# A change to a kernel

A Trainium2 kernel in raw Bass. Each change is traced through the code before it is run; then its result is given, and at the end why.

## The inputs

The reference program's inputs, by name, type and shape:

~~~text
x: float32 [2, 128, 2048]
ctx_4096: float32 [2, 2048, 2048]
L0_xattn_x1_scale: float32 [1]
L0_xattn_x1_zp: float32 [1]
L0_xattn_x2_scale: float32 [1]
L0_xattn_x2_zp: float32 [1]
L0_attn_weight: float32 [2048, 2048]
L0_attn_mask: int32 [2048, 2048]
L0_ffn_gate_t: int32 [7168, 2048]
L0_ffn_up_t: int32 [7168, 2048]
L0_ffn_down_t: int32 [2048, 7168]
L0_ffn_gate_s: float32 [7168]
L0_ffn_up_s: float32 [7168]
L0_ffn_down_s: float32 [2048]
~~~

## The kernel

This version passes the check below.

~~~python
from contextlib import ExitStack
import concourse.bass as bass
from concourse import mybir
P = 128
D = 2048
B = 2
KT = D // P
FF = 7168
FT = FF // P
BANK = 512
NB = D // BANK
BLK = 32
NBLK = D // BLK
RAW = 8
CONV = 4
EPS = 1e-5
ROUND = 2.0 ** 23
QMAX = 255.0
XSCALE = 2.0 ** 10
ALU = mybir.AluOpType
ACT = mybir.ActivationFunctionType
F32 = mybir.dt.float32
F32R = mybir.dt.float32r
F16 = mybir.dt.float16
I32 = mybir.dt.int32
U8 = mybir.dt.uint8
AXX = mybir.AxisListType.X
CTX_TILES = B * KT
ATT_TILES = 2 * KT
GU_TILES = 2 * FT
EARLY = 4
LATE = 1
SPLIT = range(2, 15)
CHUNKS = FT // 4
DOWN_TILES = NB * CHUNKS
def perceiver_layer(nc, x, ctx, x1_scale, x1_zp, x2_scale, x2_zp, w_t, mask_t, gate, up, down,
                    gate_s, up_s, down_s, out):
    with ExitStack() as es:
        def sb(name, shape, dt):
            return es.enter_context(nc.sbuf_tensor(name, shape, dt))
        def sem(name):
            return es.enter_context(nc.semaphore(name))
        raw = sb("raw", [P, RAW, D], F32)
        conv = sb("conv", [P, CONV, D], F16)
        X = sb("X", [P, B, D], F32)
        L = sb("L", [P, B, D], F32)
        xt16 = sb("xt16", [P, KT * 2 * B * P], F16)
        q1t = xt16[:, :].rearrange("p (b k s r) -> p b k s r", b=B, k=KT, s=2)
        xnt = xt16[:, :].rearrange("p (k s r) -> p k s r", k=KT, s=2)
        xt32 = sb("xt32", [P, KT, B * P], F32)
        ident = sb("ident", [P, P], F32)
        gate_lo, up_lo, gate_sum, up_sum, silu, h32 = (xt32[:, 2 * n:2 * n + 2, :] for n in range(6))
        gs = sb("gs", [P, FT], F32)
        us = sb("us", [P, FT], F32)
        blk_tot = sb("blk_tot", [P, KT * 2], F32)
        blk_on_t = sb("blk_on_t", [P, 2, BLK], F32)
        blk_on = sb("blk_on", [P, NBLK], F32)
        stats = sb("stats", [P, B, NB * 6], F32)
        small = sb("small", [P, 48], F32)
        with ExitStack() as scope:
            q8 = scope.enter_context(nc.sbuf_tensor("q8", [P, CONV + B, D], U8))
            ctx8 = [q8[:, s, :] for s in range(CONV)]
            x8 = [q8[:, CONV + b, :] for b in range(B)]
        with ExitStack() as scope:
            w_hi, w_lo = (scope.enter_context(nc.sbuf_tensor(name, [P, 2, D], F32R)) for name in ("w_hi", "w_lo"))
            xt_hi, xt_lo = (scope.enter_context(nc.sbuf_tensor(name, [P, len(SPLIT), B * P], F32R))
                            for name in ("xt_hi", "xt_lo"))
        hid = sb("hid", [P, FT, 2, B * P], F16)
        def col(n):
            return small[:, n:n + 1]
        s1, z1, s2, z2, r1, r2, zc2, dz2, s12, cdz, gmax, umax, gall, uall, fscale, finv, epsc, tmpc = map(col, range(18))
        mean_var = [small[:, 20 + 2 * b:22 + 2 * b] for b in range(B)]
        std = [col(24 + b) for b in range(B)]
        rstd = [col(26 + b) for b in range(B)]
        newt = [col(28 + b) for b in range(B)]
        shift = col(32)
        rowsum = [col(30 + b) for b in range(B)]
        bank = [es.enter_context(nc.psum_tensor(f"bank{n}", [P, BANK], F32)) for n in range(8)]
        scalars_in = sem("scalars_in")
        x_in = [sem(f"x_in{b}") for b in range(B)]
        scales_in = sem("scales_in")
        down_s_in = sem("down_s_in")
        raw_in = [sem(f"raw_in{s}") for s in range(RAW)]
        out_done_early = sem("out_done_early")
        out_done_last = sem("out_done_last")
        ident_ready = sem("ident_ready")
        step = sem("step")
        const_ready = sem("const_ready")
        var_ready = sem("var_ready")
        std_ready = sem("std_ready")
        norm_ready = sem("norm_ready")
        act_norm_ready = sem("act_norm_ready")
        shift_ready = sem("shift_ready")
        q_affine = sem("q_affine")
        q_ready = sem("q_ready")
        transposed = sem("transposed")
        hi_ready = sem("hi_ready")
        lo_ready = sem("lo_ready")
        fp32_ready = sem("fp32_ready")
        ctx_quantised = sem("ctx_quantised")
        conv_ready = sem("conv_ready")
        early_ready = sem("early_ready")
        conv_used = sem("conv_used")
        sum_done = sem("sum_done")
        mask_read = sem("mask_read")
        mask_step = sem("mask_step")
        weight_ready = sem("weight_ready")
        w_hi_ready = sem("w_hi_ready")
        w_lo_ready = sem("w_lo_ready")
        x_hi_ready = sem("x_hi_ready")
        weight_used = sem("weight_used")
        max_ready = sem("max_ready")
        max_all = sem("max_all")
        scale_ready = sem("scale_ready")
        gate_done = sem("gate_done")
        up_done = sem("up_done")
        gate_lo_ready = sem("gate_lo_ready")
        up_lo_ready = sem("up_lo_ready")
        gate_sum_ready = sem("gate_sum_ready")
        up_sum_ready = sem("up_sum_ready")
        silu_ready = sem("silu_ready")
        prod_ready = sem("prod_ready")
        high_ready = sem("high_ready")
        hidden_ready = sem("hidden_ready")
        down_ready = sem("down_ready")
        down_used = sem("down_used")
        down_row0 = sem("down_row0")
        scaled_sum = sem("scaled_sum")
        out_ready = sem("out_ready")
        down_scale = L[:, 0, :]
        def q1t_at(b, j, h):
            return (bank[4 + j][:, :].rearrange("p (m r) -> p m r", m=4), q1t[:, b, 4 * j:4 * j + 4, h, :])
        def xnt_at(b, j, h):
            return (bank[4 * b + j][:, :].rearrange("p (m r) -> p m r", m=4),
                    xnt[:, 4 * j:4 * j + 4, h, b * P:(b + 1) * P])
        block = es.enter_context(nc.Block())
        @block.sync
        def _(sp):
            sp.dma_start(X[:, 0, :], x[0]).then_inc(x_in[0], 16)
            for dst, src in ((s1, x1_scale), (z1, x1_zp), (s2, x2_scale), (z2, x2_zp)):
                sp.dma_start(dst, src.partition_broadcast(P)).then_inc(scalars_in, 16)
            sp.dma_start(X[:, 1, :], x[1]).then_inc(x_in[1], 16)
            def ctx_round(i, first):
                for s in range(RAW):
                    if not first:
                        sp.wait_ge(ctx_quantised, (i - 1) * RAW + s + 1)
                    sp.dma_start(raw[:, s, :], ctx[i * RAW + s]).then_inc(raw_in[s], 16)
            ctx_round(0, True)
            with sp.Fori(1, CTX_TILES // RAW) as i:
                ctx_round(i, False)
            def load_mask(k, s):
                sp.dma_start(raw[:, s, :].bitcast(I32), mask_t[k]).then_inc(raw_in[s], 16)
            def load_weights(k, s):
                sp.dma_start(raw[:, s, :], w_t[k]).then_inc(raw_in[s], 16)
            def load_mask_again(k, s):
                sp.wait_ge(mask_read, k - 3)
                load_mask(k, s)
            def load_weights_again(k, s, first):
                sp.wait_ge(*((weight_used, k - 3) if first else (w_lo_ready, k * 2 - 2 * (3 + SPLIT.start))))
                load_weights(k, s)
            for load, k, s in ((load_mask, 0, 0), (load_mask, 1, 2), (load_weights, 0, 1), (load_mask, 2, 4),
                               (load_weights, 1, 3), (load_mask, 3, 6), (load_weights, 2, 5)):
                sp.wait_ge(ctx_quantised, CTX_TILES - RAW + s + 1)
                load(k, s)
            load_mask_again(4, 0)
            sp.wait_ge(ctx_quantised, CTX_TILES)
            load_weights(3, 7)
            for k in range(4, 8):
                load_mask_again(k + 1, 2 * ((k + 1) % 4))
                load_weights_again(k, 2 * (k % 4) + 1, k - 4 < SPLIT.start)
            with sp.Fori(2, KT // 4 - 1) as i:
                for m in range(4):
                    load_mask_again(i * 4 + (m + 1), 2 * ((m + 1) % 4))
                    load_weights_again(i * 4 + m, 2 * m + 1, False)
            for k in range(KT - 4, KT):
                if k + 1 < KT:
                    load_mask_again(k + 1, 2 * ((k + 1) % 4))
                load_weights_again(k, 2 * (k % 4) + 1, False)
            sp.dma_start(gs[:, :], gate_s).then_inc(scales_in, 16)
            sp.dma_start(us[:, :], up_s).then_inc(scales_in, 16)
            def gu_round(i, first):
                for s in range(RAW):
                    f = i * (RAW // 2) + s // 2
                    if not first:
                        sp.wait_ge(conv_ready, (i - 1) * RAW + (CTX_TILES - EARLY) + s + 1)
                    else:
                        k = KT - RAW // 2 + s // 2
                        if s % 2 == 0:
                            sp.wait_ge(mask_read, k + 1)
                        elif k in SPLIT:
                            sp.wait_ge(w_lo_ready, 2 * (k - SPLIT.start + 1))
                        else:
                            sp.wait_ge(weight_used, k + 1)
                    src = gate[f] if s % 2 == 0 else up[f]
                    sp.dma_start(raw[:, s, :].bitcast(I32), src).then_inc(raw_in[s], 16)
            gu_round(0, True)
            for s in range(RAW):
                f = (RAW + s) // 2
                if s < EARLY:
                    sp.wait_ge(early_ready, s + 1)
                else:
                    sp.wait_ge(conv_ready, CTX_TILES - EARLY + s + 1)
                src = gate[f] if s % 2 == 0 else up[f]
                sp.dma_start(raw[:, s, :].bitcast(I32), src).then_inc(raw_in[s], 16)
            with sp.Fori(2, GU_TILES // RAW) as i:
                gu_round(i, False)
            def down_round(i, first):
                for s in range(RAW):
                    if first:
                        sp.wait_ge(conv_ready, CTX_TILES + GU_TILES - EARLY - RAW + s + 1)
                    else:
                        sp.wait_ge(down_ready, (i - 1) * RAW + s + 1)
                    sp.dma_start(raw[:, s, :].bitcast(I32), down[i * RAW + s]).then_inc(raw_in[s], 16)
            down_round(0, True)
            with sp.Fori(1, DOWN_TILES // RAW) as i:
                down_round(i, False)
            for b in range(B):
                sp.wait_ge(out_ready, (NB - 1) * B + b + 1)
                q = NB - 1
                sp.dma_start(out[b, :, q * BANK:(q + 1) * BANK],
                             X[:, b, q * BANK:(q + 1) * BANK]).then_inc(out_done_last, 16)
            sp.wait_ge(out_done_early, 16 * (NB - 1) * B)
            sp.wait_ge(out_done_last, 16 * B)
        @block.gpsimd
        def _(pool):
            nc.gpsimd.memset(ident[:, :], 0.0).then_inc(ident_ready, 1)
            pool.wait_ge(ident_ready, 1)
            nc.gpsimd.affine_select(out=ident[:, :], in_=ident[:, :], compare_op=ALU.not_equal, fill=1.0,
                                    base=0, pattern=[[-1, P]], channel_multiplier=1).then_inc(ident_ready, 1)
            pool.wait_ge(max_ready, 2)
            nc.gpsimd.partition_all_reduce(small[:, 12:14], small[:, 10:12], P,
                                           bass.bass_isa.ReduceOp.max).then_inc(max_all, 1)
            pool.wait_ge(transposed, 4 * 6)
            pool.dma_start(down_scale, down_s.partition_broadcast(P)).then_inc(down_s_in, 16)
            for q in range(NB - 1):
                for b in range(B):
                    pool.wait_ge(out_ready, q * B + b + 1)
                    pool.dma_start(out[b, :, q * BANK:(q + 1) * BANK],
                                   X[:, b, q * BANK:(q + 1) * BANK]).then_inc(out_done_early, 16)
        @block.tensor
        def _(pe):
            pe.wait_ge(ident_ready, 2)
            norms = [[(norm_ready, j + 1) for j in range(NB)],
                     [(norm_ready, 5), (norm_ready, 6), (act_norm_ready, 1), (act_norm_ready, 2)],
                     [(norm_ready, 6 + j + 1) for j in range(NB)],
                     [(norm_ready, 10 + j + 1) for j in range(NB)]]
            def transposes(b, lo_bank, n=None):
                for j in range(NB):
                    if n is not None:
                        pe.wait_ge(*norms[n][j])
                    for m in range(4):
                        k = 4 * j + m
                        last = nc.tensor.transpose(bank[lo_bank + j][:, m * P:(m + 1) * P],
                                                   L[:, b, k * P:(k + 1) * P], ident[:, :])
                    last.then_inc(transposed, 1)
            def stage1_bank(b, k, slot, j, start, stop):
                for h in range(2):
                    last = nc.tensor.matmul(bank[4 * b + j][:, :], q1t[:, b, k, h, :],
                                            conv[:, slot, j * BANK:(j + 1) * BANK],
                                            start=start and h == 0, stop=stop and h == 1)
                return last
            def stage1_tile(b, k, slot, start):
                for j in range(NB):
                    last = stage1_bank(b, k, slot, j, start, False)
                last.then_inc(conv_used, 1)
            def stage1(b, between):
                c = b * KT
                pe.wait_ge(conv_ready, c + 1)
                stage1_tile(b, 0, c % CONV, True)
                with pe.Fori(0, 2) as i:
                    for m in range(1, 1 + CONV):
                        pe.wait_ge(conv_ready, i * CONV + (c + m + 1))
                        stage1_tile(b, i * CONV + m, (c + m) % CONV, False)
                between()
                for k in range(1 + 2 * CONV, KT - LATE):
                    pe.wait_ge(conv_ready, c + k + 1)
                    stage1_tile(b, k, (c + k) % CONV, False)
                for j in range(NB):
                    for k in range(KT - LATE, KT):
                        if j == 0:
                            pe.wait_ge(conv_ready, c + k + 1)
                        last = stage1_bank(b, k, (c + k) % CONV, j, False, k == KT - 1)
                        if j == NB - 1:
                            last.then_inc(conv_used, 1)
                        elif k == KT - 1:
                            last.then_inc(sum_done, 1)
            def transpose_q1():
                pe.wait_ge(q_ready, 2)
                transposes(1, 4)
            pe.wait_ge(q_ready, 1)
            transposes(0, 4)
            pe.wait_ge(lo_ready, 4)
            stage1(0, transpose_q1)
            pe.wait_ge(lo_ready, 8)
            stage1(1, lambda: transposes(0, 0, 0))
            def stage2_bank(k, b, j):
                out, rows, cols = bank[4 * b + j][:, :], slice(b * P, (b + 1) * P), slice(j * BANK, (j + 1) * BANK)
                if k in SPLIT:
                    for xs, ws in ((xt_hi, w_hi), (xt_lo, w_hi), (xt_hi, w_lo)):
                        last = nc.tensor.matmul(out, xs[:, k - SPLIT.start, rows], ws[:, k % 2, cols],
                                                start=False, stop=False)
                    return last
                return nc.tensor.matmul(out, xt32[:, k, rows], raw[:, (2 * k + 1) % RAW, cols],
                                        start=k == 0, stop=k == KT - 1)
            def weights_are_there(k, h):
                if k in SPLIT:
                    pe.wait_ge(w_lo_ready, 2 * (k - SPLIT.start) + h + 1)
                else:
                    pe.wait_ge(weight_ready, NB + 2 * k - 1 + h)
            def stage2_row_tile(k, b):
                for j in range(NB):
                    if b == 0 and k > 0 and j % 2 == 0:
                        weights_are_there(k, j // 2)
                    last = stage2_bank(k, b, j)
                    if k == KT - 1:
                        last.then_inc(sum_done, 1)
                return last
            pe.wait_ge(fp32_ready, 4)
            for j in range(NB):
                if j == NB - 1:
                    transposes(1, 4, 1)
                pe.wait_ge(weight_ready, j + 1)
                stage2_bank(0, 0, j)
            pe.wait_ge(fp32_ready, 8)
            stage2_row_tile(0, 1).then_inc(weight_used, 1)
            for k in range(1, KT - 2):
                for b in range(B):
                    last = stage2_row_tile(k, b)
                last.then_inc(weight_used, 1)
            stage2_row_tile(KT - 2, 0)
            stage2_row_tile(KT - 1, 0)
            for j in range(NB):
                for k in (KT - 2, KT - 1):
                    last = stage2_bank(k, 1, j)
                    if j == NB - 1:
                        last.then_inc(weight_used, 1)
                    elif k == KT - 1:
                        last.then_inc(sum_done, 1)
            transposes(0, 0, 2)
            def gate_up_part(j, g, rows):
                for k in range(KT):
                    last = nc.tensor.matmul(bank[2 * j + g][:, :].rearrange("p (h r) -> p h r", h=2)[:, :, rows],
                                            conv[:, (2 * j + g) % CONV, k * P:(k + 1) * P],
                                            xnt[:, k, :, rows],
                                            start=k == 0 and rows.start == 0, stop=k == KT - 1,
                                            skip_group_check=rows.stop - rows.start < B * P)
                return last
            def gate_up(f, j, free):
                for g, done in enumerate((gate_done, up_done)):
                    pe.wait_ge(conv_ready, 2 * f + (CTX_TILES - EARLY + g + 1))
                    if free:
                        pe.wait_ge(gate_sum_ready if g == 0 else up_sum_ready, f - 3)
                    gate_up_part(j, g, slice(0, B * P)).then_inc(done, 1)
            row0, row1 = slice(0, P), slice(P, 2 * P)
            pe.wait_ge(lo_ready, 12)
            for n in range(3):
                pe.wait_ge(early_ready, n + 1)
                gate_up_part(n // 2, n % 2, row0)
            transposes(1, 4, 3)
            pe.wait_ge(early_ready, 4)
            gate_up_part(1, 1, row0)
            pe.wait_ge(lo_ready, 16)
            for n in range(4):
                gate_up_part(n // 2, n % 2, row1).then_inc(gate_done if n % 2 == 0 else up_done, 1)
            for j in range(2, 4):
                gate_up(j, j, False)
            with pe.Fori(1, FT // 4) as i:
                for j in range(4):
                    gate_up(i * 4 + j, j, True)
            def down_chunk(q, c, n, slot, start, stop):
                pe.wait_ge(down_ready, n + 1)
                for b in range(B):
                    for m in range(4):
                        for h in range(2):
                            last = nc.tensor.matmul(bank[2 * q + b][:, :],
                                                    hid[:, c * 4 + m, h, b * P:(b + 1) * P],
                                                    conv[:, slot, m * BANK:(m + 1) * BANK],
                                                    start=start and m == 0 and h == 0,
                                                    stop=stop and m == 3 and h == 1)
                    if stop and b == 0:
                        last.then_inc(down_row0, 1)
                last.then_inc(down_used, 1)
            pe.wait_ge(hidden_ready, FT - 3)
            for q in range(NB):
                n0 = q * CHUNKS
                down_chunk(q, 0, n0, n0 % CONV, True, False)
                with pe.Fori(0, (CHUNKS - 2) // CONV) as i:
                    for m in range(1, 1 + CONV):
                        down_chunk(q, i * CONV + m, i * CONV + (n0 + m), (n0 + m) % CONV, False, False)
                pe.wait_ge(hidden_ready, FT)
                down_chunk(q, CHUNKS - 1, n0 + CHUNKS - 1, (n0 + CHUNKS - 1) % CONV, False, True)
        @block.scalar
        def _(act):
            def root(n, b):
                act.wait_ge(var_ready, n + 1)
                nc.scalar.activation(std[b], newt[b], ACT.Sqrt).then_inc(std_ready, 1)
            def quantise_affine(b):
                act.wait_ge(q_affine, 2 * b + 1)
                nc.scalar.activation(x8[b], L[:, b, :], ACT.Identity, bias=z1, scale=r1).then_inc(q_affine, 1)
            def high_halves(n, at, b):
                for j in range(NB):
                    act.wait_ge(transposed, n + j + 1)
                    src, to = at(b, j, 0)
                    nc.scalar.activation(to, src, ACT.Copy).then_inc(hi_ready, 1)
            def context_round(i, first=False):
                for s in range(RAW):
                    act.wait_ge(raw_in[s], i * 16 + 16)
                    if not (first and s < CONV):
                        act.wait_ge(conv_ready, i * RAW + (s - CONV + 1))
                    nc.scalar.activation(ctx8[s % CONV], raw[:, s, :], ACT.Identity, bias=z2,
                                         scale=r2).then_inc(ctx_quantised, 1)
            act.wait_ge(const_ready, 1)
            root(0, 0)
            quantise_affine(0)
            high_halves(0, q1t_at, 0)
            context_round(0, True)
            root(1, 1)
            quantise_affine(1)
            context_round(1)
            high_halves(4, q1t_at, 1)
            context_round(2)
            root(2, 0)
            context_round(3)
            def fp32_copies(n, b):
                for j in range(NB):
                    act.wait_ge(transposed, n + j + 1)
                    nc.scalar.activation(xt32[:, 4 * j:4 * j + 4, b * P:(b + 1) * P],
                                         bank[4 * b + j][:, :].rearrange("p (m r) -> p m r", m=4),
                                         ACT.Copy).then_inc(fp32_ready, 1)
            def mask_sum(k, round, m):
                act.wait_ge(raw_in[2 * m], round * 16 + 16 * (1 + CTX_TILES // RAW))
                for c in range(2):
                    cols = slice(c * D // 2, (c + 1) * D // 2)
                    last = nc.scalar.activation(raw[:, 2 * m, cols], raw[:, 2 * m, cols].bitcast(I32), ACT.Copy,
                                                accum_out=blk_tot[:, bass.ds(k * 2 + c, 1)])
                last.then_inc(mask_read, 1)
            fp32_copies(8, 0)
            mask_sum(0, 0, 0)
            mask_sum(1, 0, 1)
            root(3, 1)
            act.wait_ge(shift_ready, 1)
            for j in range(NB // 2, NB):
                nc.scalar.activation(L[:, 1, j * BANK:(j + 1) * BANK], X[:, 1, j * BANK:(j + 1) * BANK],
                                     ACT.Identity, bias=shift, scale=rstd[1]).then_inc(act_norm_ready, 1)
            fp32_copies(12, 1)
            def x_high(lo, hi):
                nc.scalar.activation(xt_hi[:, lo - SPLIT.start:hi - SPLIT.start, :], xt32[:, lo:hi, :],
                                     ACT.Copy).then_inc(x_hi_ready, 1)
            def weights_high(k, m, first):
                for h in range(2):
                    half = slice(h * D // 2, (h + 1) * D // 2)
                    act.wait_ge(weight_ready, k * 2 + (NB - 1 + h))
                    if h == 0 and not first:
                        act.wait_ge(weight_used, k - 1)
                    nc.scalar.activation(w_hi[:, m % 2, half], raw[:, 2 * m + 1, half], ACT.Copy).then_inc(w_hi_ready, 1)
            act.wait_ge(fp32_ready, 8)
            x_high(SPLIT.start, 8)
            mask_sum(2, 0, 2)
            for k in range(2, 4):
                mask_sum(k + 1, (k + 1) // 4, (k + 1) % 4)
                weights_high(k, k % 4, True)
            x_high(8, SPLIT.stop)
            with act.Fori(1, KT // 4 - 1) as i:
                for m in range(4):
                    mask_sum(i * 4 + (m + 1), i + (m + 1) // 4, (m + 1) % 4)
                    weights_high(i * 4 + m, m, False)
            for k in range(KT - 4, KT):
                if k + 1 < KT:
                    mask_sum(k + 1, (k + 1) // 4, (k + 1) % 4)
                if k in SPLIT:
                    weights_high(k, k % 4, False)
            def early_tile(n):
                act.wait_ge(raw_in[n], 16 * (1 + (CTX_TILES + ATT_TILES) // RAW))
                nc.scalar.activation(conv[:, n, :], raw[:, n, :].bitcast(I32), ACT.Copy).then_inc(early_ready, 1)
            early_tile(0)
            early_tile(1)
            root(4, 0)
            high_halves(16, xnt_at, 0)
            early_tile(2)
            early_tile(3)
            root(5, 1)
            high_halves(20, xnt_at, 1)
            def hidden_act(f, j, free):
                scale = bass.ds(f, 1)
                act.wait_ge(gate_done, f + 1)
                if free:
                    act.wait_ge(gate_sum_ready, f - 1)
                    act.wait_ge(up_sum_ready, f - 1)
                nc.scalar.activation(gate_lo[:, j % 2, :], bank[2 * j][:, B * P:], ACT.Copy).then_inc(gate_lo_ready, 1)
                act.wait_ge(up_done, f + 1)
                nc.scalar.activation(up_lo[:, j % 2, :], bank[2 * j + 1][:, B * P:], ACT.Copy,
                                     scale=us[:, scale]).then_inc(up_lo_ready, 1)
                act.wait_ge(gate_sum_ready, f + 1)
                if free:
                    act.wait_ge(prod_ready, f - 1)
                nc.scalar.activation(silu[:, j % 2, :], gate_sum[:, j % 2, :], ACT.Silu,
                                     scale=gs[:, scale]).then_inc(silu_ready, 1)
            act.wait_ge(scale_ready, 1)
            for j in range(4):
                hidden_act(j, j, j >= 2)
            with act.Fori(1, FT // 4 - 1) as i:
                for j in range(4):
                    hidden_act(i * 4 + j, j, True)
            for j in range(3):
                hidden_act(FT - 4 + j, j, True)
            def down_tile(i, s, first):
                act.wait_ge(raw_in[s], i * 16 + 16 * (1 + (CTX_TILES + ATT_TILES + GU_TILES) // RAW))
                if first and s < CONV:
                    act.wait_ge(gate_done if s % 2 == 0 else up_done, FT - 1 + s // 2)
                else:
                    act.wait_ge(down_used, i * RAW + (s - CONV + 1))
                nc.scalar.activation(conv[:, s % CONV, :], raw[:, s, :].bitcast(I32),
                                     ACT.Copy).then_inc(down_ready, 1)
            down_tile(0, 0, True)
            down_tile(0, 1, True)
            hidden_act(FT - 1, 3, True)
            for s in range(2, RAW):
                down_tile(0, s, True)
            with act.Fori(1, DOWN_TILES // RAW) as i:
                for s in range(RAW):
                    down_tile(i, s, False)
        @block.vector
        def _(dve):
            count = [0]
            def then(ins):
                count[0] += 1
                ins.then_inc(step, 1)
                dve.wait_ge(step, count[0])
            vec = nc.vector
            dve.wait_ge(scalars_in, 64)
            vec.reciprocal(r1, s1)
            vec.reciprocal(r2, s2)
            vec.tensor_tensor(s12, s1, s2, ALU.mult)
            then(vec.tensor_scalar(zc2, z2, 0.0, QMAX, ALU.max, ALU.min))
            then(vec.tensor_scalar(zc2, zc2, ROUND, None, ALU.add))
            then(vec.tensor_scalar(zc2, zc2, ROUND, None, ALU.subtract))
            then(vec.tensor_tensor(dz2, z2, zc2, ALU.subtract))
            then(vec.tensor_tensor(cdz, s12, dz2, ALU.mult))
            vec.tensor_copy(tmpc, s12).then_inc(const_ready, 1)
            def stats_of(b, j):
                return vec.bn_stats(stats[:, b, 6 * j:6 * j + 6], X[:, b, j * BANK:(j + 1) * BANK])
            def variance(b):
                then(vec.bn_aggr(mean_var[b], stats[:, b, :]))
                vec.tensor_scalar(newt[b], mean_var[b][:, 1:2], EPS, None, ALU.add).then_inc(var_ready, 1)
            def inverse_root(n, b, scale):
                dve.wait_ge(std_ready, n + 1)
                then(vec.reciprocal(rstd[b], std[b]))
                then(vec.tensor_tensor(std[b], rstd[b], rstd[b], ALU.mult))
                then(vec.tensor_tensor(std[b], std[b], newt[b], ALU.mult))
                then(vec.tensor_scalar(std[b], std[b], -0.5 * scale, 1.5 * scale, ALU.mult, ALU.add))
                then(vec.tensor_tensor(rstd[b], rstd[b], std[b], ALU.mult))
            def normalised(b, cols):
                return vec.tensor_scalar(L[:, b, cols], X[:, b, cols], mean_var[b][:, 0:1], rstd[b],
                                         ALU.subtract, ALU.mult)
            def normalise(n, b, scale):
                inverse_root(n, b, scale)
                for j in range(NB):
                    normalised(b, slice(j * BANK, (j + 1) * BANK)).then_inc(norm_ready, 1)
            def low_halves(n, at, b):
                for j in range(NB):
                    dve.wait_ge(hi_ready, n + j + 1)
                    src, to = at(b, j, 1)
                    high = at(b, j, 0)[1]
                    vec.tensor_tensor(to, src, high, ALU.subtract).then_inc(lo_ready, 1)
            def quantise_x(b):
                dve.wait_ge(x_in[b], 16)
                for j in range(NB):
                    last = stats_of(b, j)
                then(last)
                variance(b)
                inverse_root(b, b, 1.0)
                normalised(b, slice(0, D)).then_inc(q_affine, 1)
                dve.wait_ge(q_affine, 2 * b + 2)
                vec.tensor_scalar(L[:, b, :], x8[b], z1, None, ALU.subtract).then_inc(q_ready, 1)
                dve.wait_ge(q_ready, b + 1)
                then(vec.reduce_sum(rowsum[b], L[:, b, :], AXX))
                then(vec.tensor_tensor(rowsum[b], rowsum[b], cdz, ALU.mult))
                then(vec.tensor_scalar(X[:, b, :], X[:, b, :], rowsum[b], None, ALU.subtract))
            def context_round(i, first, slots=range(RAW)):
                for s in slots:
                    dve.wait_ge(ctx_quantised, i * RAW + (s + 1))
                    if not (first and s < CONV):
                        dve.wait_ge(conv_used, i * RAW + (s - CONV + 1))
                    vec.tensor_scalar(conv[:, s % CONV, :], ctx8[s % CONV], zc2, None,
                                      ALU.subtract).then_inc(conv_ready, 1)
            def residual_bank(n, b, j, scale):
                dve.wait_ge(sum_done, n + j)
                cols = slice(j * BANK, (j + 1) * BANK)
                then(vec.scalar_tensor_tensor(X[:, b, cols], bank[4 * b + j][:, :], scale, X[:, b, cols],
                                              ALU.mult, ALU.add))
                stats_of(b, j)
            def residual(n, b, scale, last_done, between={}, first=0):
                cols = [slice(j * BANK, (j + 1) * BANK) for j in range(NB)]
                added = {}
                for j in range(first, NB + 1):
                    if j < NB:
                        dve.wait_ge(*((sum_done, n + j) if j < NB - 1 or not last_done else last_done))
                        vec.scalar_tensor_tensor(X[:, b, cols[j]], bank[4 * b + j][:, :], scale, X[:, b, cols[j]],
                                                 ALU.mult, ALU.add).then_inc(step, 1)
                        count[0] += 1
                        added[j] = count[0]
                    if j > first:
                        dve.wait_ge(step, added[j - 1])
                        last = stats_of(b, j - 1)
                    if j in between and j < NB:
                        between[j]()
                then(last)
                variance(b)
                if NB in between:
                    between[NB]()
            quantise_x(0)
            low_halves(0, q1t_at, 0)
            context_round(0, True)
            quantise_x(1)
            context_round(1, False)
            low_halves(4, q1t_at, 1)
            context_round(2, False, range(0, 4))
            residual(1, 0, s12, (conv_used, KT))
            context_round(2, False, range(4, RAW))
            normalise(2, 0, 1.0)
            context_round(3, False)
            def blocks_on(k):
                dve.wait_ge(mask_read, k + 1)
                vec.tensor_scalar(blk_on_t[:, :, :], blk_tot[:, bass.ds(k * 2, 2)].unsqueeze(2).to_broadcast([P, 2, BLK]),
                                  0.0, None, ALU.is_gt).then_inc(mask_step, 1)
                dve.wait_ge(mask_step, k * 2 + 1)
                vec.transpose(blk_on[:, :], blk_on_t[:, :, :].rearrange("p c n -> p (c n)")).then_inc(mask_step, 1)
                dve.wait_ge(mask_step, k * 2 + 2)
            def mask_weights(s, lo, hi):
                w = raw[:, s, :].rearrange("p (n c) -> p n c", c=BLK)[:, lo:hi, :]
                on = blk_on[:, lo:hi].unsqueeze(2).to_broadcast([P, hi - lo, BLK])
                vec.tensor_tensor(w, w, on, ALU.mult).then_inc(weight_ready, 1)
            def mask_weights_0(*banks):
                dve.wait_ge(raw_in[1], 16 * (1 + CTX_TILES // RAW))
                for j in banks:
                    mask_weights(1, j * BANK // BLK, (j + 1) * BANK // BLK)
            def masked_tile(k, round, m):
                blocks_on(k)
                dve.wait_ge(raw_in[2 * m + 1], round * 16 + 16 * (1 + CTX_TILES // RAW))
                mask_weights(2 * m + 1, 0, NBLK // 2)
                mask_weights(2 * m + 1, NBLK // 2, NBLK)
            def split_tile(k, round, m):
                masked_tile(k, round, m)
                for h in range(2):
                    half = slice(h * D // 2, (h + 1) * D // 2)
                    dve.wait_ge(w_hi_ready, k * 2 - (2 * SPLIT.start - 1 - h))
                    vec.tensor_tensor(w_lo[:, m % 2, half], raw[:, 2 * m + 1, half],
                                      w_hi[:, m % 2, half].bitcast(F32), ALU.subtract).then_inc(w_lo_ready, 1)
            def x_low(n, lo, hi):
                dve.wait_ge(x_hi_ready, n + 1)
                parts = slice(lo - SPLIT.start, hi - SPLIT.start)
                vec.tensor_tensor(xt_lo[:, parts, :], xt32[:, lo:hi, :], xt_hi[:, parts, :].bitcast(F32), ALU.subtract)
            residual(4, 1, s12, (conv_used, 2 * KT),
                     {1: lambda: blocks_on(0), 3: lambda: mask_weights_0(0, 1), NB: lambda: mask_weights_0(2)})
            inverse_root(3, 1, 1.0)
            vec.tensor_scalar(shift, mean_var[1][:, 0:1], rstd[1], -1.0, ALU.mult, ALU.mult).then_inc(shift_ready, 1)
            for j in range(NB // 2):
                normalised(1, slice(j * BANK, (j + 1) * BANK)).then_inc(norm_ready, 1)
            mask_weights_0(3)
            masked_tile(1, 0, 1)
            x_low(0, SPLIT.start, 8)
            split_tile(2, 0, 2)
            split_tile(3, 0, 3)
            x_low(1, 8, SPLIT.stop)
            with dve.Fori(1, KT // 4 - 1) as i:
                for m in range(4):
                    split_tile(i * 4 + m, i, m)
            for k in range(KT - 4, KT):
                (split_tile if k in SPLIT else masked_tile)(k, k // 4, k % 4)
            def gate_up_tile(f, i, j, g, free):
                s = 2 * j + g
                dve.wait_ge(raw_in[s], i * 16 + 16 * (1 + (CTX_TILES + ATT_TILES) // RAW))
                if free:
                    dve.wait_ge(gate_done if g == 0 else up_done, f - 1)
                vec.tensor_copy(conv[:, s % CONV, :], raw[:, s, :].bitcast(I32)).then_inc(conv_ready, 1)
            def hidden_tile(f, j):
                dve.wait_ge(gate_lo_ready, f + 1)
                vec.tensor_tensor(gate_sum[:, j % 2, :], bank[2 * j][:, 0:B * P], gate_lo[:, j % 2, :],
                                  ALU.add).then_inc(gate_sum_ready, 1)
                dve.wait_ge(up_lo_ready, f + 1)
                vec.scalar_tensor_tensor(up_sum[:, j % 2, :], bank[2 * j + 1][:, 0:B * P], us[:, bass.ds(f, 1)],
                                         up_lo[:, j % 2, :], ALU.mult, ALU.add).then_inc(up_sum_ready, 1)
                dve.wait_ge(up_sum_ready, f + 1)
                dve.wait_ge(silu_ready, f + 1)
                vec.tensor_tensor(h32[:, j % 2, :], up_sum[:, j % 2, :], silu[:, j % 2, :],
                                  ALU.mult).then_inc(prod_ready, 1)
                dve.wait_ge(prod_ready, f + 1)
                high, low = (hid[:, bass.ds(f, 1), h, :].rearrange("p a r -> p (a r)") for h in range(2))
                vec.tensor_copy(high, h32[:, j % 2, :]).then_inc(high_ready, 1)
                dve.wait_ge(high_ready, f + 1)
                vec.tensor_tensor(low, h32[:, j % 2, :], high, ALU.subtract).then_inc(hidden_ready, 1)
            dve.wait_ge(scales_in, 32)
            vec.tensor_reduce(gmax, gs[:, :], AXX, ALU.max, apply_absolute_value=True).then_inc(max_ready, 1)
            vec.tensor_reduce(umax, us[:, :], AXX, ALU.max, apply_absolute_value=True).then_inc(max_ready, 1)
            residual_bank(7, 0, 0, 1.0)
            residual_bank(7, 0, 1, 1.0)
            residual(7, 0, 1.0, None, first=2)
            normalise(4, 0, XSCALE)
            residual_bank(11, 1, 0, 1.0)
            low_halves(8, xnt_at, 0)
            residual(11, 1, 1.0, (weight_used, KT), first=1)
            normalise(5, 1, XSCALE)
            low_halves(12, xnt_at, 1)
            dve.wait_ge(max_all, 1)
            then(vec.tensor_scalar(fscale, gall, uall, float(D) ** 2, ALU.mult, ALU.mult))
            then(vec.tensor_scalar(fscale, fscale, 1e-30, 1e30, ALU.max, ALU.min))
            then(vec.tensor_scalar(fscale.bitcast(I32), fscale.bitcast(I32), 0x7F800000, None, ALU.bitwise_and))
            then(vec.tensor_scalar(finv, fscale, 2.0 ** -14, None, ALU.mult))
            then(vec.reciprocal(fscale, finv))
            then(vec.tensor_scalar(gs[:, :], gs[:, :], 1.0 / XSCALE, None, ALU.mult))
            vec.tensor_scalar(us[:, :], us[:, :], fscale, 1.0 / XSCALE, ALU.mult, ALU.mult).then_inc(scale_ready, 1)
            for j in range(2, 4):
                for g in range(2):
                    gate_up_tile(j, 0, j, g, True)
                hidden_tile(j - 2, j - 2)
            with dve.Fori(1, FT // 4) as i:
                for j in range(4):
                    for g in range(2):
                        gate_up_tile(i * 4 + j, i, j, g, True)
                    hidden_tile(i * 4 + (j - 2), (j - 2) % 4)
            for f in range(FT - 2, FT):
                hidden_tile(f, f % 4)
            dve.wait_ge(down_s_in, 16)
            then(vec.tensor_scalar(down_scale, down_scale, finv, None, ALU.mult))
            for q in range(NB):
                cols = slice(q * BANK, (q + 1) * BANK)
                for b in range(B):
                    if b == 0:
                        dve.wait_ge(down_row0, q + 1)
                    else:
                        dve.wait_ge(down_used, (q + 1) * CHUNKS)
                    part = L[:, 1, b * BANK:(b + 1) * BANK]
                    then(vec.tensor_tensor(part, bank[2 * q + b][:, :], down_scale[:, cols], ALU.mult))
                    vec.tensor_tensor(X[:, b, cols], X[:, b, cols], part, ALU.add).then_inc(out_ready, 1)
def kernel(x, ctx_4096, L0_xattn_x1_scale, L0_xattn_x1_zp, L0_xattn_x2_scale, L0_xattn_x2_zp,
           L0_attn_weight, L0_attn_mask, L0_ffn_gate_t, L0_ffn_up_t, L0_ffn_down_t,
           L0_ffn_gate_s, L0_ffn_up_s, L0_ffn_down_s):
    import numpy as np
    import concourse.bacc as bacc
    from concourse import mybir as mb
    from concourse.bass_utils import run_bass_kernel_spmd
    def tiles_of_up(w):
        w = np.asarray(w).reshape(FT, P, KT, P).transpose(0, 3, 2, 1)
        return np.ascontiguousarray(w).reshape(FT, P, D)
    down = np.asarray(L0_ffn_down_t).T.reshape(CHUNKS, 4, P, NB, BANK).transpose(3, 0, 2, 1, 4)
    mask = np.asarray(L0_attn_mask).T.reshape(KT, P // BLK, BLK, 2, NBLK // 2, BLK).transpose(0, 1, 4, 3, 2, 5)
    data = {
        "x": np.asarray(x),
        "ctx": np.asarray(ctx_4096).reshape(CTX_TILES, P, D),
        "x1_scale": np.asarray(L0_xattn_x1_scale), "x1_zp": np.asarray(L0_xattn_x1_zp),
        "x2_scale": np.asarray(L0_xattn_x2_scale), "x2_zp": np.asarray(L0_xattn_x2_zp),
        "w_t": np.ascontiguousarray(np.asarray(L0_attn_weight).T).reshape(KT, P, D),
        "mask_t": np.ascontiguousarray(mask).reshape(KT, P, D),
        "gate": tiles_of_up(L0_ffn_gate_t),
        "up": tiles_of_up(L0_ffn_up_t),
        "down": np.ascontiguousarray(down).reshape(DOWN_TILES, P, D),
        "gate_s": np.ascontiguousarray(np.asarray(L0_ffn_gate_s).reshape(FT, P).T),
        "up_s": np.ascontiguousarray(np.asarray(L0_ffn_up_s).reshape(FT, P).T),
        "down_s": np.asarray(L0_ffn_down_s),
    }
    nc = bacc.Bacc("TRN2", target_bir_lowering=False, num_devices=1)
    args = [nc.dram_tensor(f"in_{name}", a.shape, mb.dt.from_np(a.dtype), kind="ExternalInput").ap()
            for name, a in data.items()]
    out = nc.dram_tensor("out", (B, P, D), mb.dt.float32, kind="ExternalOutput").ap()
    perceiver_layer(nc, *args, out)
    result = run_bass_kernel_spmd(nc, [{f"in_{name}": a for name, a in data.items()}], core_ids=[0])
    return result.results[0]["out"]
~~~

## The check

Each version is built for the chip and then run in the instruction-level simulator with its race detector on. The run must end, and the outputs must be finite and agree with the reference within bounds. A version can fail by a data race, a semaphore race, a deadlock, NaN or inf, wrong values, a read of memory that it has not written, or a refusal by the build. The simulator fills memory that was never written with NaN and refuses most reads of bytes that still belong to an earlier tile.

## Change 1, to the kernel above

~~~diff
--- before.py
+++ after.py
@@ -73,6 +73,8 @@
         std = [col(24 + b) for b in range(B)]
         rstd = [col(26 + b) for b in range(B)]
         newt = [col(28 + b) for b in range(B)]
+        half_var = [col(33 + b) for b in range(B)]
+        root_step = [col(35 + b) for b in range(B)]
         shift = col(32)
         rowsum = [col(30 + b) for b in range(B)]
         bank = [es.enter_context(nc.psum_tensor(f"bank{n}", [P, BANK], F32)) for n in range(8)]
@@ -81,6 +83,7 @@
         scales_in = sem("scales_in")
         down_s_in = sem("down_s_in")
         raw_in = [sem(f"raw_in{s}") for s in range(RAW)]
+        last_half_in = sem("last_half_in")
         out_done_early = sem("out_done_early")
         out_done_last = sem("out_done_last")
         ident_ready = sem("ident_ready")
@@ -109,6 +112,7 @@
         w_lo_ready = sem("w_lo_ready")
         x_hi_ready = sem("x_hi_ready")
         weight_used = sem("weight_used")
+        x2_copied = sem("x2_copied")
         max_ready = sem("max_ready")
         max_all = sem("max_all")
         scale_ready = sem("scale_ready")
@@ -172,10 +176,14 @@
                 for m in range(4):
                     load_mask_again(i * 4 + (m + 1), 2 * ((m + 1) % 4))
                     load_weights_again(i * 4 + m, 2 * m + 1, False)
-            for k in range(KT - 4, KT):
-                if k + 1 < KT:
-                    load_mask_again(k + 1, 2 * ((k + 1) % 4))
+            for k in range(KT - 4, KT - 2):
+                load_mask_again(k + 1, 2 * ((k + 1) % 4))
                 load_weights_again(k, 2 * (k % 4) + 1, False)
+            load_weights_again(KT - 2, RAW - 3, False)
+            load_mask_again(KT - 1, RAW - 2)
+            sp.wait_ge(w_lo_ready, 2 * (KT - 4 - SPLIT.start))
+            sp.dma_start(raw[:, RAW - 1, 0:D // 2], w_t[KT - 1][:, 0:D // 2]).then_inc(raw_in[RAW - 1], 16)
+            sp.dma_start(raw[:, RAW - 1, D // 2:], w_t[KT - 1][:, D // 2:]).then_inc(last_half_in, 16)
             sp.dma_start(gs[:, :], gate_s).then_inc(scales_in, 16)
             sp.dma_start(us[:, :], up_s).then_inc(scales_in, 16)
             def gu_round(i, first):
@@ -323,19 +331,26 @@
                 stage2_bank(0, 0, j)
             pe.wait_ge(fp32_ready, 8)
             stage2_row_tile(0, 1).then_inc(weight_used, 1)
-            for k in range(1, KT - 2):
+            for k in range(1, KT - 3):
                 for b in range(B):
                     last = stage2_row_tile(k, b)
                 last.then_inc(weight_used, 1)
+                if KT - 3 - NB <= k:
+                    j = k - (KT - 3 - NB)
+                    nc.tensor.matmul(bank[j][:, :], ident[:, :], X[:, 0, j * BANK:(j + 1) * BANK],
+                                     start=False, stop=False)
+            stage2_row_tile(KT - 3, 0)
+            for j in range(NB // 2):
+                stage2_bank(KT - 3, 1, j)
             stage2_row_tile(KT - 2, 0)
             stage2_row_tile(KT - 1, 0)
             for j in range(NB):
-                for k in (KT - 2, KT - 1):
-                    last = stage2_bank(k, 1, j)
+                for k in (KT - 3, KT - 2, KT - 1):
+                    if k > KT - 3 or j >= NB // 2:
+                        last = stage2_bank(k, 1, j)
                     if j == NB - 1:
                         last.then_inc(weight_used, 1)
-                    elif k == KT - 1:
-                        last.then_inc(sum_done, 1)
+                last = last if j == NB - 1 else last.then_inc(sum_done, 1)
             transposes(0, 0, 2)
             def gate_up_part(j, g, rows):
                 for k in range(KT):
@@ -464,17 +479,21 @@
                 for m in range(4):
                     mask_sum(i * 4 + (m + 1), i + (m + 1) // 4, (m + 1) % 4)
                     weights_high(i * 4 + m, m, False)
-            for k in range(KT - 4, KT):
-                if k + 1 < KT:
+            for k in range(KT - 4, KT - 1):
+                if k + 2 < KT:
                     mask_sum(k + 1, (k + 1) // 4, (k + 1) % 4)
                 if k in SPLIT:
                     weights_high(k, k % 4, False)
+            mask_sum(KT - 1, KT // 4 - 1, 3)
             def early_tile(n):
                 act.wait_ge(raw_in[n], 16 * (1 + (CTX_TILES + ATT_TILES) // RAW))
                 nc.scalar.activation(conv[:, n, :], raw[:, n, :].bitcast(I32), ACT.Copy).then_inc(early_ready, 1)
+            for j in range(NB):
+                act.wait_ge(sum_done, 7 + j)
+                nc.scalar.activation(X[:, 0, j * BANK:(j + 1) * BANK], bank[j][:, :], ACT.Copy).then_inc(x2_copied, 1)
+            root(4, 0)
             early_tile(0)
             early_tile(1)
-            root(4, 0)
             high_halves(16, xnt_at, 0)
             early_tile(2)
             early_tile(3)
@@ -542,13 +561,13 @@
             def variance(b):
                 then(vec.bn_aggr(mean_var[b], stats[:, b, :]))
                 vec.tensor_scalar(newt[b], mean_var[b][:, 1:2], EPS, None, ALU.add).then_inc(var_ready, 1)
+                vec.tensor_scalar(half_var[b], mean_var[b][:, 1:2], EPS, -0.5, ALU.add, ALU.mult)
             def inverse_root(n, b, scale):
                 dve.wait_ge(std_ready, n + 1)
                 then(vec.reciprocal(rstd[b], std[b]))
-                then(vec.tensor_tensor(std[b], rstd[b], rstd[b], ALU.mult))
-                then(vec.tensor_tensor(std[b], std[b], newt[b], ALU.mult))
-                then(vec.tensor_scalar(std[b], std[b], -0.5 * scale, 1.5 * scale, ALU.mult, ALU.add))
-                then(vec.tensor_tensor(rstd[b], rstd[b], std[b], ALU.mult))
+                vec.tensor_scalar(std[b], rstd[b], scale, None, ALU.mult)
+                then(vec.scalar_tensor_tensor(root_step[b], rstd[b], rstd[b], half_var[b], ALU.mult, ALU.mult))
+                then(vec.scalar_tensor_tensor(rstd[b], root_step[b], 1.5, std[b], ALU.add, ALU.mult))
             def normalised(b, cols):
                 return vec.tensor_scalar(L[:, b, cols], X[:, b, cols], mean_var[b][:, 0:1], rstd[b],
                                          ALU.subtract, ALU.mult)
@@ -638,6 +657,8 @@
                 blocks_on(k)
                 dve.wait_ge(raw_in[2 * m + 1], round * 16 + 16 * (1 + CTX_TILES // RAW))
                 mask_weights(2 * m + 1, 0, NBLK // 2)
+                if isinstance(k, int) and k == KT - 1:
+                    dve.wait_ge(last_half_in, 16)
                 mask_weights(2 * m + 1, NBLK // 2, NBLK)
             def split_tile(k, round, m):
                 masked_tile(k, round, m)
@@ -692,9 +713,12 @@
             dve.wait_ge(scales_in, 32)
             vec.tensor_reduce(gmax, gs[:, :], AXX, ALU.max, apply_absolute_value=True).then_inc(max_ready, 1)
             vec.tensor_reduce(umax, us[:, :], AXX, ALU.max, apply_absolute_value=True).then_inc(max_ready, 1)
-            residual_bank(7, 0, 0, 1.0)
-            residual_bank(7, 0, 1, 1.0)
-            residual(7, 0, 1.0, None, first=2)
+            for j in range(NB):
+                dve.wait_ge(sum_done, 7 + j)
+                last = vec.bn_stats(stats[:, 0, 6 * j:6 * j + 6], bank[j][:, :])
+            then(last)
+            variance(0)
+            dve.wait_ge(x2_copied, NB)
             normalise(4, 0, XSCALE)
             residual_bank(11, 1, 0, 1.0)
             low_halves(8, xnt_at, 0)
~~~

### Trace

1. Hunks in order.
 - `small` gains `half_var` (columns 33, 34) and `root_step` (35, 36).
 - New semaphores are `last_half_in` and `x2_copied`.
 - The SP tail loads weights 14 before mask 15, and splits weights 15 into two half DMAs into raw slot 7.
 - PE's loop now ends at k = 12. It adds X[:, 0] into banks 0-3 through `ident`, and defers part of k = 13 for row tile 1.
 - ACT reorders its mask/weight tail, copies banks 0-3 to X[:, 0], and runs `root(4, 0)` before the early tiles.
 - DVE writes `half_var` and shortens the Newton step.
 - `masked_tile` waits `last_half_in` for k = 15.
 - DVE takes `bn_stats` straight from banks 0-3 and waits `x2_copied`.

2. Do the new columns collide? `mean_var` holds 20-23, `std` 24-25, `rstd` 26-27, `newt` 28-29, `rowsum` 30-31 and `shift` 32. Columns 33-36 are free within 48.

3. Is the Newton step still right? `half_var` = (var + EPS)·(-0.5). `std` becomes scale·r. `root_step` = r·r·half_var. The result is (root_step + 1.5)·scale·r, which equals the old formula.
 The `half_var` write carries no increment. The reciprocal after it on the same strict-FIFO engine is waited for through `then` before the read. The new `std` write is followed by the waited `root_step` instruction before `rstd` reads it. ACT's next write of `std[b]` waits for a later `var_ready`. This closes.

4. SP tail.
 - k = 12 loads mask 13 into slot 2 and weights 12 into slot 1.
 - k = 13 loads mask 14 into slot 4 and weights 13 into slot 3.
 - Weights 14 go to slot 5 after `w_lo_ready` ≥ 18, the end of tile 10.
 - Mask 15 goes to slot 6 after `mask_read` ≥ 12, the end of mask 11.
 - Weights 15 go to slot 7 after `w_lo_ready` ≥ 2·(12 − 2) = 20, the end of tile 11.

 The first half increments `raw_in[7]` by 16, so later totals are unchanged. DVE multiplies blocks 0-31 (columns 0-1023) after that count, and blocks 32-63 after `last_half_in` ≥ 16. The k = 15 call comes from a Python loop, so `isinstance(k, int)` holds. The later gate/up load into slot 7 waits `weight_used` ≥ 16, after PE's uses of both halves. Each half has its own semaphore, so no mixed count arises.

5. ACT tail.
 - k = 12 does mask 13 then high half 12.
 - k = 13 does mask 14 then high half 13.
 - k = 14 skips the mask sum and does high half 14.
 - Mask 15 follows.

 DVE's tile 14 needs only mask 14, so no cycle forms. `weights_high(14)` waits `weight_used` ≥ 13. PE gives 1 for k = 0 and 12 for k = 1..12, making 13 before it blocks on tile 14. Slot 0 of `w_hi`/`w_lo` then no longer serves k = 12. Tile 13 lives in slot 1, and k = 15 is not in `SPLIT`, so deferring its row 1 matmuls loses nothing.

6. PE tail counts. The trigger 9 ≤ k gives j = 0, 1, 2, 3 for k = 9, 10, 11, 12, so each of banks 0-3 receives X once, with `start=False`. Its `has_written` bits were set by k = 0's start. Both operands are fp32 in SBUF.
 Row tile 1 of k = 13 does banks 4 and 5 early and banks 6 and 7 in the final loop. At j = 3, k = 13, 14, 15 each increment `weight_used`, so 13 becomes 16. `sum_done` is 6 after stage 1, then 7-10 from row 0 and 11-13 from row 1's banks 4-6. These match DVE's waits of 11, 12, 13 and `(weight_used, KT)`.

7. Who wrote X[:, 0] before PE's identity matmul reads it? `residual(1, 0, ...)` did, with steps waited for before `normalise(2, 0, ...)` raised `norm_ready`, which PE waited for. ACT's overwrite of X waits `sum_done` ≥ 7 + j, after that matmul in PE's in-order completion. The old residual scale was 1.0, so bank = product + X is the same value.

8. Can ACT's earlier waits stall everything? PE raises 7-10 without any early tile. The scales DMAs precede the gate loads, so DVE can pass `scales_in`. DVE's variance feeds `root(4, 0)`, and ACT's four copies precede it. DVE then waits `x2_copied` ≥ 4 before normalising X. PE's new transposes into banks 0-3 wait `norm_ready` ≥ 7 onward, after both readers. No deadlock appears.

9. Who else reads bank j while ACT copies it? ACT runs `act.wait_ge(sum_done, 7 + j)` and then reads `bank[j][:, :]`. DVE runs `dve.wait_ge(sum_done, 7 + j)` and then `bn_stats(..., bank[j][:, :])`. For j = 0 both are released by the increment to 7, and likewise by 8, 9 and 10. Both read all 128 partitions and all 512 columns of the same bank.
 Does any line order one after the other? `x2_copied` is waited for only after all four `bn_stats` and `variance(0)`. The `var_ready` that this `variance(0)` raises is first waited for in `root(4, 0)`, after all four copies. Neither lies between the pair.

10. Does it matter that both are reads? As plain bytes, two reads do not conflict. The Trainium skill's PSUM page says that two engines on one bank and quadrant raise `PSUM_COLLISION`, a ScalarE read with a VectorE read included, and that colliding readers mostly get wrong data. The previous code had only DVE read these banks for the residual, and its `hidden_tile` reads follow ACT's reads of the same bank through `gate_lo_ready` and `up_lo_ready`. The new pair has no such order. If both engines have finished their prior work when 7 arrives, the two reads start together.

11. Weighing. Counts, slots, arithmetic and WAR orders all close. The one open place is the unordered ACT and DVE reads of banks 0-3, four times over. The forecast is a PSUM bank conflict. The doubt is whether the race detector counts a pair of reads; if it does not, nothing else found here stops the version.

Verdict before the run: it fails with a data race (chance of passing: 46 in 100).

### Result

The version failed with a data race.

~~~text
PsumBankConflict: PSUM bank conflict (core 0): Activation READ(bank0) and the earlier DVE READ(bank0) both use PSUM bank 0, partitions 0-31, and nothing orders them: the earlier instruction is DVE instruction #215 and engine Activation is only synchronized with DVE instructions through #211.
Prior Instruction I-4931 : DVE BNStats wait:S[sum_done]>=7 out=[dt.float32@stats_set:[[48, 128], [1, 6]]] in=[dt.float32@bank0_set:[[512, 128], [1, 512]]] 
Current Instruction I-4207 : ACT Activation wait:S[sum_done]>=7 out=[dt.float32@X_set:[[4096, 128], [1, 512]]] in=[dt.float32@bank0_set:[[512, 128], [1, 512]], 0, 1, 0] func=ActivationFunctionType.Copy  update:S[x2_copied]++1
~~~

## Trying a fix

Step 9 found this pair and step 10 named its penalty. DVE instruction #215, `BNStats` waiting `sum_done` >= 7, and ACT's `Copy` into `X_set` under that same wait both read bank 0; ACT knows DVE only through #211. Ordering `bn_stats` behind `x2_copied` bank by bank cures all four pairs.

~~~diff
--- before.py
+++ after.py
@@ -716,4 +716,5 @@
             for j in range(NB):
                 dve.wait_ge(sum_done, 7 + j)
+                dve.wait_ge(x2_copied, j + 1)
                 last = vec.bn_stats(stats[:, 0, 6 * j:6 * j + 6], bank[j][:, :])
             then(last)
~~~

ACT's copy of bank j raises `x2_copied` to j + 1 on completion, so `bn_stats` on bank j starts after that read, while ACT may be on another bank. No cycle forms: the four copies wait only for `sum_done` 7 to 10, which PE raises without the statistics, and `root(4, 0)` follows the copies. No count changes, and the later wait for `NB` is already met. The remaining risk is a second fault that the conflict hid, or a bound missed through the identity matmul. Chance of passing: 88 in 100.

The patched version passed the check.

The run confirms that the patched version raises no conflict in banks 0-3 and stays within the bounds; it was not run on a chip. The patch cures the fault with one wait per bank. It gives up a start of `bn_stats` on bank j before ACT's copy of that bank has ended. Both `dve.wait_ge(sum_done, 7 + j)` and the later `dve.wait_ge(x2_copied, NB)` are now implied and could go.

## Why change 1 failed

The rule is in the Trainium skill's PSUM page: two engines on one bank and quadrant need an order, read against read included. Before the change, only DVE read banks 0-3 for this residual, and its `bn_stats` took X from SBUF.

A chip is exposed too: the page measures such a pair of reads raising the error. This kernel on a chip is not run; harm needs the two reads to overlap in time.

The trace in hindsight. The forecast was right, by the true cause. Step 9 decided it by looking for an order between the two readers, and step 10 supplied the rule for two reads. The open doubt of step 11, whether the detector counts a pair of reads, is settled by the message: it does, for two engines on one bank. The patched version keeps the split load, the deferred k = 13 matmuls and the shorter Newton step, so the check raises nothing against them.

To carry over. When a change gives a PSUM bank an access from a second engine, read or write, look for an order between the two accesses, direct or through another engine. A shared wait on the producing matmul does not order two readers, and accesses of two engines that overlap in time collide by bank and quadrant, two reads included.
